# A change to a kernel

A Trainium2 kernel in raw Bass. Each change is traced through the code before it is run; then its result is given, and at the end why.

## The inputs

From the reference program:

~~~python
kernel_name = 'mk_vit_tower_d1_tok_img512_r4_0ab9c4'
~~~

The reference program's inputs, by name, type and shape:

~~~text
x: float32 [128, 3, 224, 224]
L0_tok_W: float32 [128, 2352]
L0_tok_b: float32 [128]
L0_tok_class_token: float32 [1, 128]
L0_tok_pos_embed: float32 [65, 128]
L0_attn_W_c: float32 [256, 128]
L0_ffn_ln_in_g: float32 [128]
L0_ffn_ln_in_b: float32 [128]
L0_ffn_router_w: float32 [128, 16]
L0_ffn_router_b: float32 [16]
L0_ffn_ew1: float32 [16, 128, 512]
L0_ffn_eb1: float32 [16, 512]
L0_ffn_ew2: float32 [16, 512, 128]
L0_ffn_eb2: float32 [16, 128]
L0_ffn_sw1: float32 [128, 256]
L0_ffn_sb1: float32 [256]
L0_ffn_sw2: float32 [256, 128]
L0_ffn_sb2: float32 [128]
L0_ffn_ff_ln_g: float32 [128]
L0_ffn_ff_ln_b: float32 [128]
L0_ffn_ff_w1: float32 [128, 512]
L0_ffn_ff_b1: float32 [512]
L0_ffn_ff_w2: float32 [512, 128]
L0_ffn_ff_b2: float32 [128]
~~~

## The kernel

This version passes the check below. Parts that the changes do not touch are left out, as marked.

~~~python
from contextlib import ExitStack
import numpy as np
import concourse.bass as bass
from concourse import mybir
F32 = mybir.dt.float32
F32R = mybir.dt.float32r
BF16 = mybir.dt.bfloat16
U32 = mybir.dt.uint32
I32 = mybir.dt.int32
ALU = mybir.AluOpType
ACT = mybir.ActivationFunctionType
AX = mybir.AxisListType
P = 128
D = 128
# ... lines 15 to 17 left out
KROWS = CH * PATCH
PATCH_TILES = BATCH * SEQ // P
TILES = PATCH_TILES + 1
GT = 4
GTOK = GT * P
GIMG = GTOK // SEQ
GROUPS = PATCH_TILES // GT
TOKENS = TILES * P
E, DH, DS = 16, 512, 256
EC, SC = DH // P, DS // P
TOPK = 2
TEMP = 0.7
SHARED = 0.25
EPS = 1e-5
EROWS = 256
EH = EROWS // P
CAP = -(-TOKENS // EROWS) * EROWS + EROWS
EXPERT_TILES = (TOKENS * TOPK + E * (EROWS - 1)) // EROWS
SPARE_TILES = EXPERT_TILES - TOKENS * TOPK // EROWS
ZROWS = E * CAP + SPARE_TILES * EROWS
MAIN = 21
BLOCKS = ((0, 32), (32, 64), (64, KROWS))
EXTRA = PATCH - MAIN
W_TILES = -(-MAIN // 4)
FOURTH = 96
DVE_GAPS = [(0, 0), (0, 2), (0, 4), (1, 4), (1, 6), (1, 0), (1, 2)]
POOL_GAPS = [(0, 1), (0, 3), (0, 5), (0, 6), (0, 7), (1, 3), (1, 5), (1, 7), (1, 1)]
# ... lines 45 to 50 stand in the diff
FILL, EARLY = 7, 12
assert EARLY % 2 == 0 and EARLY + 4 == GROUPS
SH_ORDER = list(range(GROUPS + 1))
C_ID, C_MASK, C_CLS, C_KEEP, C_IOTA, C_PREF, C_BASE, C_TILE = 0, 128, 192, 193, 194, 210, 338, 354
C_TOK, C_NONE = C_TILE + 1, C_TILE + 1 + TILES
C_CAP = C_NONE + 2
C_END = C_CAP + 2 * EH
ZW = D + 2
V_EB1, V_EB2 = 0, E * EC
V_SB1 = V_EB2 + E
V_SB2 = V_SB1 + SC
V_FB1 = V_SB2 + 1
V_FB2 = V_FB1 + EC
V_LG, V_LB, V_FG, V_FB, V_TB = V_FB2 + 1, V_FB2 + 2, V_FB2 + 3, V_FB2 + 4, V_FB2 + 5
V_END = V_TB + 1
# ... lines 66 to 82 left out
def build(nc, consts, x, tok_w, tok_b, cls_tok, pos, w_c, ln_g, ln_b, r_w, r_b, ew1, eb1, ew2, eb2,
          sw1, sb1, sw2, sb2, f_g, f_b, fw1, fb1, fw2, fb2, out):
    with ExitStack() as ctx:
        def sb(name, shape, dt=F32):
            return ctx.enter_context(nc.sbuf_tensor(name, shape, dt))
        def sem(name):
            return ctx.enter_context(nc.semaphore(name))
        def dram(name, shape, dt=F32):
            return nc.dram_tensor(name, shape, dt, kind="Internal").ap()
        z_rows = dram("z_rows", [ZROWS, ZW])
        y_tok = dram("y_tok", [TOPK * TOKENS + 2 * EROWS, D])
        r_dram = dram("r_dram", [P, TILES, D])
        ht_dram = dram("ht_dram", [P, TILES, P])
        cst = sb("cst", [P, C_END])
        ident = cst[:, C_ID:C_ID + P]
        mask = cst[:, C_MASK:C_MASK + SEQ]
        iota = cst[:, C_IOTA:C_IOTA + E]
        pref = sb("pref", [P, P], BF16)
        ones = sb("ones", [P, P], BF16)
        neghalf = sb("neghalf", [P, 2 * GT])
        spare = sb("spare", [P, 1])
        cols = sb("cols", [P, V_END])
# ... lines 105 to 111 stand in the diff
        hcls = sb("hcls", [P, D])
        vcls = sb("vcls", [P, D])
        ejb = sb("ejb", [P, EXPERT_TILES])
        w_all = sb("w_all", [P, TILES * TOPK])
        base = sb("base", [P, E])
        XCOLS = GIMG * NP * IMG
        XZ = XCOLS // 4
        region = sb("region", [P, 2 * XCOLS])
        xb = [region[:, u * XCOLS:(u + 1) * XCOLS] for u in range(2)]
        wnat = region[:, XCOLS:XCOLS + CH * PATCH * PATCH].rearrange("h (c y x) -> h c y x", c=CH, y=PATCH)
        wlaid = region[:, XCOLS + CH * PATCH * PATCH:XCOLS + CH * PATCH * PATCH + P * MAIN]\
            .rearrange("h (r s) -> h r s", s=MAIN)
        carved = [0]
        def carve(n):
            carved[0] += n
            assert carved[0] <= 2 * XCOLS
            return region[:, carved[0] - n:carved[0]]
        W = EC * P
# ... lines 130 to 132 left out
        assert carved[0] <= XCOLS
        shared_with_stage3 = carved[0]
        w1b = [carve(W) for _ in range(4)]
        w2b = [carve(W).rearrange("p (c d) -> p c d", c=EC) for _ in range(4)]
        eh_at = carved[0]
        ehT = [carve(EC * EROWS).rearrange("p (c r) -> p c r", c=EC) for _ in range(2)]
        zin = [carve(EH * ZW).rearrange("p (h d) -> p h d", h=EH) for _ in range(4)]
        h2T = [carve(EROWS) for _ in range(2)]
        yout = [carve(EH * D).rearrange("p (h d) -> p h d", h=EH) for _ in range(2)]
        fw1_t = carve(DH)
        fw2_t = carve(EC * D).rearrange("p (c d) -> p c d", c=EC)
        r_at = carved[0]
        r_res = carve(TILES * D)
        HT_LOW = (XCOLS - r_at) // GTOK
        sh_res = carve(TILES * D)
        carved[0] = shared_with_stage3
        moe = [carve(GT * D).rearrange("p (t d) -> p t d", t=GT) for _ in range(2)]
        z4 = carve(GT * D).rearrange("p (t d) -> p t d", t=GT)
        h4T = carve(GTOK)
        ffs = carve(EC * GTOK).rearrange("p (c r) -> p c r", c=EC)
        assert carved[0] <= eh_at
        carved[0] = eh_at
        gat = [carve(GT * TOPK * D).rearrange("p (t k d) -> p t k d", t=GT, k=TOPK) for _ in range(2)]
        assert 2 * GT * TOPK * D <= 2 * EC * EROWS + 4 * EH * ZW + 2 * EROWS + 2 * EH * D
# ... lines 157 to 164 stand in the diff
        wparts = sb("wparts", [P, 2 * DH + 2 * DS], F32R)
        h4h, h4l = (parts[:, i * GTOK:(i + 1) * GTOK] for i in (0, 2))
        hth, htl = ([parts[:, i * GTOK:(i + 1) * GTOK] for i in at] for at in ((4, 1), (5, 3)))
        fw1h, fw1l = (wparts[:, i * DH:(i + 1) * DH] for i in range(2))
        sw1h, sw1l = (wparts[:, 2 * DH + i * DS:2 * DH + (i + 1) * DS] for i in range(2))
        def tm(name):
            return sb(name, [P, GT, D])
        h = [tm(f"h{u}") for u in range(2)]
        xh = tm("xh")
        vp = tm("vp")
        fm = sb("fm", [P, 4 * GTOK])
        xT, aT, cT, hF = (fm[:, i * GTOK:(i + 1) * GTOK] for i in range(4))
        th = aT
        th3 = th.rearrange("p (t d) -> p t d", t=GT)
        xs = sb("xs", [P, GIMG, SEQ])
# ... lines 180 to 230 left out
        bank = [ctx.enter_context(nc.psum_tensor(f"bank{i}", [P, 512], F32)) for i in range(8)]
        def tiles_of(b, w=D):
            return bank[b][:, 0:GT * w].rearrange("p (t d) -> p t d", t=GT)
        pa = bank[0]
        t1, t2, s_ps, t3 = tiles_of(2), bank[3], tiles_of(4), bank[5]
        c_ps, w_ps, t5 = bank[5], bank[3], bank[3]
        SHU_BANK, SHD_BANK = (1, 6), (0, 2)
        TIN_BANK, TEJ_BANK = 7, 5
        H2_STEP = 3
        l_ps = bank[7][:, P:P + GT * E].rearrange("p (t e) -> p t e", t=GT)
        p_ps = bank[7][:, 0:(GT + 1) * E].rearrange("p (t e) -> p t e", t=GT + 1)
        w_laid, pads_zeroed = sem("w_laid"), sem("pads_zeroed")
        ld_id, ld_const, ld_w = sem("ld_id"), sem("ld_const"), sem("ld_w")
        memset_done, neghalf_set, dve_setup = sem("memset_done"), sem("neghalf_set"), sem("dve_setup")
        cls_var, cls_rstd, xcls_ready = sem("cls_var"), sem("cls_rstd"), sem("xcls_ready")
# ... lines 246 to 251 stand in the diff
        hF_ready, t1_done, h_ready = sem("hF_ready"), sem("t1_done"), sem("h_ready")
        var1_ready, rstd1_ready, xh_ready, vp_ready = sem("var1_ready"), sem("rstd1_ready"), sem("xh_ready"), sem("vp_ready")
        t2_done, xT_ready, s_done, smax_ready = sem("t2_done"), sem("xT_ready"), sem("s_done"), sem("smax_ready")
        e_ready, a_ready, t3_done, aT_ready = sem("e_ready"), sem("a_ready"), sem("t3_done"), sem("aT_ready")
        c_done, cT_ready, w_done, th_ready = sem("c_done"), sem("cT_ready"), sem("w_done"), sem("th_ready")
        var2_ready, rstd2_ready, z_ready = sem("var2_ready"), sem("rstd2_ready"), sem("z_ready")
        r_ready, t5_done, hT_ready, l_done = sem("r_ready"), sem("t5_done"), sem("hT_ready"), sem("l_done")
        rs_ready = sem("rs_ready")
        gate_ready, gexp_ready, m2_ready, p_done, pos_ready = (
            sem("gate_ready"), sem("gexp_ready"), sem("m2_ready"), sem("p_done"), sem("pos_ready"))
        dve_step = sem("dve_step")
        r_free, hT_free = sem("r_free"), sem("hT_free")
        z_free = [sem(f"z_free{u}") for u in range(2)]
        tab_step, tab_ready, spare_zeroed, tails_zeroed = sem("tab_step"), sem("tab_ready"), sem("spare_zeroed"), sem("tails_zeroed")
        tail_ready, ejb_done, ejt_ready, tej_done = sem("tail_ready"), sem("ejb_done"), sem("ejt_ready"), sem("tej_done")
# ... lines 267 to 295 left out
        def groups(eng, first, last, body):
            assert (last - first) % 2 == 0
            with eng.Fori(0, (last - first) // 2) as i:
                for j in range(first, first + 2):
                    body(i * 2 + j, j % 2, i + j // 2)
        def one(body, g):
            body(g, g % 2, g // 2)
        def plain(eng):
            eng.sem_inc(wait_carried, 1)
        def sh_tiles(i):
            return GT if SH_ORDER[i] < GROUPS else 1
        def ht_in(i):
            w = sh_tiles(i) * P
            return r_res[:, i * GTOK:i * GTOK + w] if i < EARLY else ht3[i % 2][:, 0:w]
        def col(n):
            return cols[:, n:n + 1]
        def half(k, u):
            return xb[k].rearrange("p (u t x) -> p u t x", u=HALVES, x=PATCH)[:, u]
        def block_parts(k, u, n):
            lo, hi = BLOCKS[n]
            buf = half(k, u)
            hi = lo + P - FOURTH
            return buf[FOURTH:P, :, n * EXTRA:(n + 1) * EXTRA], buf[lo:hi, :, MAIN:PATCH]
        def zero_gap(eng, g, b, done):
            w = XCOLS // GIMG
# ... lines 321 to 326 stand in the diff
            eng.wait_ge(tail_ready, 1)
            for n in range(0, E, 4):
                for row in row_numbers(eng, tail[0:1, n:n + 4]):
                    eng.dma_start(z_rows[bass.ds(row, EROWS)].rearrange("(p h) d -> p h d", p=P), zsrc)\
                       .then_inc(tails_zeroed, 16)
        block = ctx.enter_context(nc.Block())
        @block.sync
        def _(sp):
            def load_x(g, k, u):
                for b in range(u * HIMG, (u + 1) * HIMG):
                    if isinstance(g, int) and g < 2:
                        for eng_zeroed, order in ((gap_zeroed_dve, DVE_GAPS), (gap_zeroed_pool, POOL_GAPS)):
                            if (g, b) in order:
                                sp.wait_ge(eng_zeroed, order.index((g, b)) + 1)
                    dst = xb[k][0:KROWS].rearrange("p (b n w) -> p b n w", b=GIMG, n=NP)[:, b]
                    for c in range(CH):
# ... lines 343 to 349 stand in the diff
                sp.wait_ge(hT_ready, r + 1)
                sp.dma_start(ht_dram[:, bass.ds(tile, nt)],
                             hT[:, 0:nt * P].rearrange("p (t c) -> p t c", t=nt)).then_inc(hT_free, 16)
                sp.wait_ge(r_ready, r + 1)
                sp.dma_start(r_dram[:, bass.ds(tile, nt)], rr[:, 0:nt]).then_inc(r_free, 16)
            sp.dma_start(cst[:, :], consts).then_inc(ld_id, 16)
            sp.dma_start(wnat, tok_w.rearrange("h (c y x) -> h c y x", c=CH, y=PATCH)).then_inc(ld_w, 16)
            load_x(0, 0, 0)
            load_x(0, 0, 1)
            load_x(1, 1, 0)
            load_x(1, 1, 1)
            def step(g, k, h, nt=GT):
                reload_x(g + 2, k, 0)
                stores(g - 1, 1 - k, h - 1 + k, nt)
                reload_x(g + 2, k, 1)
            reload_x(2, 0, 0)
            reload_x(2, 0, 1)
            step(1, 1, 0, nt=1)
            for g in range(2, GROUPS - 2):
                one(step, g)
            def load_ht(i):
                q, nt = SH_ORDER[i], sh_tiles(i)
                sp.wait_ge(hT_free, 16 * (q + 2) if nt == GT else 16)
                if i >= EARLY + 2:
                    sp.wait_ge(htl_ready, i - 1)
                sp.dma_start(ht_in(i).rearrange("p (t c) -> p t c", t=nt),
                             ht_dram[:, q * GT:q * GT + nt]).then_inc(ht_loaded[i], 16)
            sp.wait_ge(xact_ready, units_before(GROUPS - 1, 0))
            for dst, src in ((sw1_t, sw1), (sw2_t, sw2.rearrange("(c p) d -> p c d", p=P)),
                             (sbq[:, :], sb2.partition_broadcast(P))):
                sp.dma_start(dst, src).then_inc(sh_loaded, 16)
            for i in range(HT_LOW):
                load_ht(i)
            one(stores, GROUPS - 3)
            sp.wait_ge(memset_done, 1)
            for s in range(2, SPARE_TILES):
                at = E * CAP + s * EROWS
                sp.dma_start(z_rows[at:at + EROWS].rearrange("(p h) d -> p h d", p=P), zsrc).then_inc(spare_zeroed, 16)
            sp.wait_ge(xact_ready, units_before(GROUPS, 0))
            for i in range(HT_LOW, EARLY):
                load_ht(i)
            one(stores, GROUPS - 2)
            sp.wait_ge(xunit_used, units_before(GROUPS, 0))
            sp.dma_start(eb2_rows, eb2.rearrange("e d -> (e d)").partition_broadcast(P)).then_inc(eb2_loaded, 16)
            one(stores, GROUPS - 1)
            one(stores, GROUPS)
            zero_tails(sp)
            def expert_weights(j, n):
                ex = sp.value_load(ejc[0:1, bass.ds(j, 1)], min_val=0, max_val=E - 1)
                sp.wait_ge(w1l_ready, j - 3) if n >= 4 else None
                sp.dma_start(w1b[n % 4], ew1[bass.ds(ex, 1)].rearrange("o d h -> d (o h)")).then_inc(w1_loaded[n % 4], 16)
                sp.wait_ge(down_done, j - 3) if n >= 4 else None
                sp.dma_start(w2b[n % 4], ew2[bass.ds(ex, 1)].rearrange("o (c p) d -> p (o c) d", p=P))\
                  .then_inc(w2_loaded[n % 4], 16)
            def first_row(j):
                return sp.value_load(rowj[0:1, bass.ds(j, 1)], min_val=0, max_val=ZROWS - EROWS)
            def expert_rows(j, n, row=None):
                row = first_row(j) if row is None else row
                sp.wait_ge(dstf_ready, j - 3) if n >= 4 else None
                sp.dma_start(zin[n % 4], z_rows[bass.ds(row, EROWS)].rearrange("(p h) d -> p h d", p=P))\
# ... lines 410 to 451 left out
            def load_gat(q, k, nt=GT):
                if not (isinstance(q, int) and q < 2):
# ... lines 454 to 468 left out
            groups(sp, 0, GROUPS - 4, step3)
# ... lines 470 to 475 left out
        def _(act):
            loads = [(vecs[V_EB1:V_EB2], eb1.rearrange("e (c p) -> (e c) p", p=P)),
                     (vecs[V_EB2:V_SB1], eb2), (vecs[V_SB1:V_SB2], sb1.rearrange("(c p) -> c p", p=P)),
                     (vecs[V_SB2:V_FB1], sb2.unsqueeze(0)), (vecs[V_FB1:V_FB2], fb1.rearrange("(c p) -> c p", p=P)),
                     (vecs[V_FB2:V_LG], fb2.unsqueeze(0)), (vecs[V_LG:V_LB], ln_g.unsqueeze(0)),
                     (vecs[V_LB:V_FG], ln_b.unsqueeze(0)), (vecs[V_FG:V_FB], f_g.unsqueeze(0)),
                     (vecs[V_FB:V_TB], f_b.unsqueeze(0)), (vecs[V_TB:V_END], tok_b.unsqueeze(0)),
                     (pos_t[0:SEQ], pos[1:SEQ + 1]), (pos_t[SEQ:P], pos[1:SEQ + 1]),
                     (hcls[:, :], cls_tok[0].partition_broadcast(P)), (pos0, pos[0].partition_broadcast(P)),
                     (wc[:, :, :], w_c.rearrange("(k f) o -> f k o", k=2)), (rw[:, :], r_w),
                     (rb[:, :], r_b.partition_broadcast(P))]
            assert len(loads) == N_LOADS
            for dst, src in loads:
                act.dma_start(dst, src).then_inc(ld_const, 16)
            act.wait_ge(ld_w, 16)
            act.wait_ge(pads_zeroed, 1)
            for c in range(1, CH):
                act.activation(wlaid[:, c:KROWS:CH], wnat[:, c, :, 0:MAIN], ACT.Copy).then_inc(w_laid, 1)
# ... lines 494 to 511 stand in the diff
                        ins = act.activation(xlast[:, :], src[:, :, MAIN - 1], ACT.Copy)
                    ins.then_inc(xact_ready, 1)
            def take_patch(g):
                act.wait_ge(xunit_used, units_before(g, HALVES))
                act.activation(hF[:, :], pa[:, :], ACT.Identity, bias=col(V_TB)).then_inc(hF_ready, 1)
            def take_x(g):
                act.wait_ge(t2_done, g + 1)
                act.activation(xT, t2[:, :], ACT.Copy)
                act.activation(xs[:, :, 0:SEQ - 1], t2[:, :].rearrange("p (i s) -> p i s", s=SEQ)[:, :, 0:SEQ - 1],
                               ACT.Copy).then_inc(xT_ready, 1)
            def take_z(g, k, h, nt=GT):
                if not (isinstance(g, int) and g == 0):
                    act.wait_ge(hT_free, g * 16)
                act.wait_ge(t5_done, g + 1)
                act.activation(hT[:, 0:nt * P], t5[:, 0:nt * P], ACT.Identity, scale=col(V_LG), bias=col(V_LB))\
                   .then_inc(hT_ready, 1)
            def take_r(g, k, h, nt=GT):
                if not (isinstance(g, int) and g == 0):
# ... lines 530 to 540 left out
            def take_a(g):
                act.wait_ge(t3_done, g + 1)
                act.activation(aT[:, :], t3[:, :], ACT.Copy).then_inc(aT_ready, 1)
            def take_c(g):
                act.wait_ge(c_done, g + 1)
                act.activation(cT[:, :], c_ps[:, :], ACT.Copy).then_inc(cT_ready, 1)
# ... lines 547 to 549 left out
            def ht_high(i):
# ... lines 551 to 554 left out
                act.activation(hth[i % 2][:, 0:w], ht_in(i), ACT.Copy).then_inc(hth_ready, 1)
            def sh_silu(i):
                w = sh_tiles(i) * P
                for c in range(SC):
# ... lines 559 to 561 left out
                    act.activation(shs[i % 2][:, c, 0:w], bank[SHU_BANK[c]][:, 0:w], ACT.Silu, bias=col(V_SB1 + c))\
# ... lines 563 to 568 left out
            def body(g, k, h, ahead=2, nt=GT, fill=False):
                def high(lo, hi):
                    if ahead:
                        copy_units(g + 1, 1 - k, lo, hi)
                def high_next(lo, hi):
                    if ahead > 1:
                        copy_units(g + 2, k, lo, hi)
                high(4, 5)
                if fill:
                    shared(0)
                    shared(1)
                take_x(g)
                high(5, 7)
                if fill:
                    shared(2)
# ... lines 584 to 589 stand in the diff
                high(9, 10)
                if fill:
# ... lines 592 to 598 stand in the diff
                route_b(g, nt)
                if ahead:
                    take_patch(g + 1)
                high_next(0, 1)
                take_w(g + 1)
                high_next(1, 4)
            copy_units(0, 0, 0, UNITS)
            act.wait_ge(setup_t, 1)
            act.activation(cols[:, :], bank[7][:, 0:V_END], ACT.Copy).then_inc(cols_ready, 1)
            act.wait_ge(setup_t, 2)
            act.activation(xclsT, bank[7][:, P:2 * P], ACT.Copy).then_inc(xclsT_ready, 1)
            act.activation(xs[:, :, SEQ - 1], bank[7][:, P:P + GIMG], ACT.Copy)
            act.wait_ge(cols_ready, 1)
            take_w(0, 1)
            copy_units(0, 0, UNITS, HALVES * UNITS)
# ... lines 614 to 617 left out
            groups(act, 1, GROUPS - 3, body)
            one(body, GROUPS - 3)
            body(GROUPS - 2, 0, GROUPS // 2 - 1, ahead=1)
# ... lines 621 to 623 left out
            body(GROUPS - 1, 1, GROUPS // 2 - 1, ahead=0, fill=True)
            shared(5)
            shared(6)
            one(take_z, GROUPS)
            one(take_r, GROUPS)
# ... lines 629 to 634 left out
            def take_in(j, n):
                act.wait_ge(h2l_ready, j - 1) if n > 1 else None
                act.wait_ge(tin_done, j + 1)
                act.activation(h2T[n % 2], bank[TIN_BANK][:, 0:EROWS], ACT.Identity, scale=col(V_LG), bias=col(V_LB))\
                   .then_inc(h2T_ready, 1)
            def silus(j, n, ahead=True):
                if ahead:
# ... lines 642 to 644 left out
                for c in range(EC):
                    act.wait_ge(up_done, j * EC + c + 1)
                    act.activation(ehT[n % 2][:, c], bank[1 + c][:, 0:EROWS], ACT.Silu, bias=bias[c])\
# ... lines 648 to 659 left out
            for j in range(EXPERT_TILES - 4, EXPERT_TILES):
                silus(j, j, ahead=j + 1 < EXPERT_TILES)
            def silu3(n, b, dst, bias, w):
                act.wait_ge(u_done, n + 1)
                act.activation(dst[:, 0:w], bank[b][:, 0:w], ACT.Silu, bias=bias).then_inc(u_used, 1)
            def z_in(q, nt=GT):
                act.wait_ge(tz_done, q + 1)
                act.activation(h4T[:, 0:nt * P], bank[5][:, 0:nt * P], ACT.Identity, scale=col(V_FG), bias=col(V_FB))
                act.activation(h4h[:, 0:nt * P], bank[5][:, 0:nt * P], ACT.Identity, scale=col(V_FG), bias=col(V_FB))\
                   .then_inc(h4T_ready, 1)
            def z_norm(q, k, nt=GT):
                act.wait_ge(nmr_ready, q + 1)
                if not (isinstance(q, int) and q == 0):
# ... lines 673 to 694 left out
            groups(act, 0, GROUPS - 2, step3)
            one(step3, GROUPS - 2)
            step3(GROUPS - 1, 1, GROUPS // 2 - 1, z1=1)
            step3(GROUPS, 0, GROUPS // 2, z1=0, now=1)
        @block.gpsimd
        def _(pool):
            pool.memset(neghalf[:, :], -0.5).then_inc(neghalf_set, 1)
            pool.wait_ge(neghalf_set, 1)
            for n in range(8):
                zero_gap(pool, *POOL_GAPS[n], gap_zeroed_pool)
            pool.wait_ge(wp_t, W_TILES)
            zero_gap(pool, *POOL_GAPS[8], gap_zeroed_pool)
            pool.wait_ge(gap_zeroed_pool, len(POOL_GAPS))
            def rstd(var_ready, n, dst, var, ready):
                pool.wait_ge(var_ready, n)
                pool.tensor_tensor(dst, var, neghalf[:, 0:var.shape[1]], ALU.pow).then_inc(ready, 1)
            pool.wait_ge(memset_done, 1)
            for u in range(2):
# ... lines 713 to 718 stand in the diff
                plain(pool)
                for t in range(first, nt):
                    for s in range(TOPK):
# ... lines 722 to 737 stand in the diff
            scatter(GROUPS, 0)
            def store_y(j, n):
                pool.wait_ge(yout_ready, j + 1)
                plain(pool)
                for i in range(EH):
                    pool.indirect_dma_start(y_tok, bass.IndirectOffsetOnAxis(dsti[n % 2][:, i:i + 1], 0),
                                            yout[n % 2][:, i], None).then_inc(y_free[n % 2], 16)
            store_y(0, 0)
            store_y(1, 1)
            with pool.Fori(1, EXPERT_TILES // 2) as i:
                for n in range(2):
                    store_y(i * 2 + n, n)
            def norms3(q, k, h, nt=GT):
                if not (isinstance(q, int) and q == 0):
                    pool.wait_ge(z4_ready, q)
# ... lines 753 to 756 left out
            for q in range(2):
                one(norms3, q)
            groups(pool, 2, GROUPS, norms3)
            norms3(GROUPS, 0, 0, 1)
        @block.vector
        def _(dve):
            def move_block(g, k, h, u, n):
# ... lines 764 to 766 left out
                dve.tensor_copy(dst, src).then_inc(block_moved, 1)
# ... lines 768 to 774 left out
            for buf in (var1, var2):
                dve.memset(buf[:, :], 1.0)
# ... lines 777 to 779 left out
            dve.wait_ge(pads_zeroed, 1)
            dve.wait_ge(ld_w, 16)
            dve.tensor_copy(wlaid[:, 0:KROWS:CH], wnat[:, 0, :, 0:MAIN]).then_inc(w_laid, 1)
            for j, (lo, hi) in enumerate(BLOCKS):
                for c in range(CH):
                    first = lo + (c - lo) % CH
                    rows = len(range(first, hi, CH))
                    y = (first - c) // CH
                    at = FOURTH + first - lo
                    dve.tensor_copy(wlaid[:, at:at + CH * (rows - 1) + 1:CH, j * EXTRA:(j + 1) * EXTRA],
                                    wnat[:, c, y:y + rows, MAIN:PATCH]).then_inc(w_laid, 1)
            zero_gap(dve, *DVE_GAPS[3], gap_zeroed_dve)
            zero_gap(dve, *DVE_GAPS[4], gap_zeroed_dve)
            dve.wait_ge(w_laid, CH + CH * len(BLOCKS))
            zero_gap(dve, *DVE_GAPS[5], gap_zeroed_dve)
# ... lines 795 to 800 stand in the diff
            n = [0]
            def link(ins):
                n[0] += 1
                ins.then_inc(dve_setup, 1)
            def settle():
                dve.wait_ge(dve_setup, n[0])
            link(dve.tensor_copy(pref[:, :], cst[:, C_PREF:C_PREF + P]))
            link(dve.tensor_copy(base[:, :], cst[:, C_BASE:C_BASE + E]))
            link(dve.tensor_tensor(hcls[:, :], hcls[:, :], pos0, ALU.mult))
            settle()
            link(dve.bn_stats(st[:, 0], hcls[:, :]))
            settle()
            link(dve.bn_aggr(mv[:, 0], st[:, 0]))
            settle()
            dve.tensor_scalar(var1[:, 0:1], mv[:, 0, 1:2], EPS, None, ALU.add).then_inc(cls_var, 1)
            dve.wait_ge(cls_rstd, 1)
            dve.tensor_scalar(xcls, hcls[:, :], mv[:, 0, 0:1], rstd1[:, 0:1], ALU.subtract, ALU.mult)\
# ... lines 818 to 830 left out
            def normalise(dst, src, mv, scale, nt):
                for t in range(nt):
                    ins = dve.tensor_scalar(dst[:, t, 0:D], src[:, t], mv[:, t, 0:1], scale[:, t:t + 1],
                                            ALU.subtract, ALU.mult)
# ... lines 835 to 840 left out
            def shared_weights():
# ... lines 842 to 846 left out
                dve.tensor_tensor(sw1l, sw1_t, sw1h, ALU.subtract).then_inc(sw_parts, 1)
            def ht_low(i):
                w = sh_tiles(i) * P
                dve.wait_ge(hth_ready, i + 1)
                dve.tensor_tensor(htl[i % 2][:, 0:w], ht_in(i), hth[i % 2][:, 0:w], ALU.subtract).then_inc(htl_ready, 1)
# ... lines 852 to 859 left out
            def body(r, k, h_, nt=GT, attn=True, ahead=2, fill=False):
# ... lines 861 to 870 left out
                def move(n):
                    if ahead:
                        move_block(r + 1, 1 - k, h_ + k, 1, n)
                def move_next(n):
                    if ahead > 1:
# ... lines 876 to 888 left out
                if not (isinstance(r, int) and r == 0):
# ... lines 890 to 901 left out
                if attn:
# ... lines 903 to 908 left out
                    dve.tensor_tensor(s_t[:, :, :], s_t[:, :, :], bc(mx[:, :].unsqueeze(2), [P, GT, SEQ]),
                                      ALU.subtract).then_inc(smax_ready, 1)
# ... lines 911 to 936 left out
                if ahead > 1:
# ... lines 938 to 958 left out
                dve.tensor_tensor(d18[:, 0:nt, 0:E], lg[:, 0:nt], bc(top, [P, nt, E]), ALU.subtract)
                dve.tensor_tensor(d18[:, 0:nt, E:E + TOPK], m8[:, 0:nt, 0:TOPK], bc(top, [P, nt, TOPK]),
                                  ALU.subtract).then_inc(gate_ready, 1)
# ... lines 962 to 988 left out
                assert m[0] == A_STEPS * attn + R_STEPS, m[0]
            for g, u in ((0, 1), (1, 0)):
                for j in range(len(BLOCKS)):
                    move_block(g, g, 0, u, j)
            body(0, 0, 0, nt=1)
            groups(dve, 1, GROUPS - 3, body)
            one(body, GROUPS - 3)
            body(GROUPS - 2, 0, GROUPS // 2 - 1, ahead=1)
# ... lines 997 to 999 left out
            body(GROUPS - 1, 1, GROUPS // 2 - 1, ahead=0, fill=True)
            sh_rows(3)
            body(GROUPS, 0, GROUPS // 2, attn=False, ahead=0)
# ... lines 1003 to 1010 left out
            tlink(dve.tensor_tensor(cnt[:, :], base[:, :], ebase, ALU.subtract))
            tlink(dve.tensor_scalar(cnti[:, :], cnt[:, :], float(EROWS - 1), None, ALU.add))
            tlink(dve.tensor_scalar(nti[:, :], cnti[:, :], EROWS.bit_length() - 1, None, ALU.arith_shift_right))
# ... lines 1014 to 1019 left out
            tlink(dve.tensor_scalar(tj[:, :], tj[:, :], cst[:, C_TILE:C_TILE + 1], float(-EROWS), ALU.subtract, ALU.mult))
# ... lines 1021 to 1025 left out
            tlink(dve.tensor_scalar(ejc[:, :], bank[TEJ_BANK][0:1, 0:EXPERT_TILES], float(E - 1), None, ALU.min))
            dve.tensor_copy(rowj[:, :], bank[TEJ_BANK][0:1, P:P + EXPERT_TILES]).then_inc(tab_ready, 1)
            dve.wait_ge(ejb_done, 1)
            tlink(dve.tensor_copy(ejb[:, :], bank[7][:, 0:EXPERT_TILES]))
# ... lines 1030 to 1034 left out
            def rows_out(j, n, h_):
# ... lines 1036 to 1043 left out
                dve.tensor_tensor(yout[n % 2], bank[5 + n % 2][:, 0:EROWS].rearrange("p (h d) -> p h d", h=EH),
                                  bc(bias.unsqueeze(1), [P, EH, D]), ALU.add).then_inc(yout_ready, 1)
            def split_w1(j, n, h):
# ... lines 1047 to 1050 left out
                dve.tensor_tensor(w1l[n % 2], w1b[n % 4], w1h[n % 2], ALU.subtract).then_inc(w1l_ready, 1)
            def split_rows(j, n):
# ... lines 1053 to 1059 left out
                dve.tensor_tensor(h2l[n % 2], h2T[n % 2], h2h[n % 2], ALU.subtract).then_inc(h2l_ready, 1)
            def step2(j, n, q=0):
                static = isinstance(j, int)
# ... lines 1063 to 1078 left out
            dve.tensor_tensor(fw1l, fw1_t, fw1h, ALU.subtract).then_inc(fw_parts, 1)
# ... lines 1080 to 1105 left out
            def mix(q, k, h_, nt=GT):
                dve.wait_ge(gat_loaded[k], h_ * 16 + 16)
                if not (isinstance(q, int) and q < 2):
# ... lines 1109 to 1117 left out
            def step_of(q, at):
                dve.wait_ge(dve_step3, q * DVE_STEPS3 + at)
            def norm(q, nt=GT):
                if not (isinstance(q, int) and q == 0):
# ... lines 1122 to 1133 left out
            def h4_low(q, nt=GT):
                dve.wait_ge(h4T_ready, q + 1)
                dve.tensor_tensor(h4l[:, 0:nt * P], h4T[:, 0:nt * P], h4h[:, 0:nt * P], ALU.subtract).then_inc(h4l_ready, 1)
# ... lines 1137 to 1171 left out
            groups(dve, 1, GROUPS - 3, step3)
            step3(GROUPS - 3, 1, GROUPS // 2 - 2)
            step3(GROUPS - 2, 0, GROUPS // 2 - 1, m2=1)
            step3(GROUPS - 1, 1, GROUPS // 2 - 1, m1=1, m2=0)
            step3(GROUPS, 0, GROUPS // 2, m1=0, m2=0)
            out3(GROUPS, 0, 1)
        @block.tensor
        def _(pe):
            pe.wait_ge(ld_id, 16)
            pe.wait_ge(memset_done, 1)
            pe.wait_ge(w_laid, CH + CH * len(BLOCKS))
            for s in range(MAIN):
                ins = pe.transpose(bank[s // 4][:, (s % 4) * P:(s % 4 + 1) * P], wlaid[:, :, s], ident)
                if s % 4 == 3 or s == MAIN - 1:
                    ins.then_inc(wp_t, 1)
# ... lines 1187 to 1197 stand in the diff
                    ins = pe.transpose(dst(t), src(t), ident)
                ins.then_inc(done, 1)
            def scores(g):
                pe.wait_ge(xT_ready, g + 1)
                pe.wait_ge(dve_step, g * DVE_STEPS + H2_STEP)
                for t in range(GT):
                    ins = pe.matmul(s_ps[:, t], xT[:, t * P:(t + 1) * P],
                                    xs[:, 2 * t:2 * t + 2].rearrange("p i s -> p (i s)"), start=True, stop=True)
                ins.then_inc(s_done, 1)
            def context(g):
                pe.wait_ge(vp_ready, g + 1)
                pe.wait_ge(aT_ready, g + 1)
                for t in range(GT):
                    ins = pe.matmul(c_ps[:, t * P:(t + 1) * P], vp[:, t], aT[:, t * P:(t + 1) * P], start=True, stop=True)
                ins.then_inc(c_done, 1)
# ... lines 1213 to 1232 left out
            def sh_up(i):
# ... lines 1234 to 1236 left out
                for c in range(SC):
                    if i > 0:
                        pe.wait_ge(shu_used, SC * (i - 1) + c + 1)
                    for n, (wt, v) in enumerate(terms):
                        ins = pe.matmul(bank[SHU_BANK[c]][:, 0:w], wt[:, c * P:(c + 1) * P], v[i % 2][:, 0:w],
                                        start=n == 0, stop=n == len(terms) - 1)
                    ins.then_inc(shu_done, 1)
            def sh_down(i):
# ... lines 1245 to 1247 left out
                for t in range(sh_tiles(i)):
                    for c in range(SC):
                        ins = pe.matmul(bank[SHD_BANK[i % 2]][:, t * P:(t + 1) * P], shs[i % 2][:, c, t * P:(t + 1) * P],
# ... lines 1251 to 1256 left out
            def body(g, k, h, ahead=True, nt=GT, fill=False):
                def patches(lo, hi):
                    if ahead:
# ... lines 1260 to 1282 left out
                    sh_up(3)
                    sh_down(2)
                pe.wait_ge(a_ready, g + 1)
                transposes(lambda t: t3[:, t * P:(t + 1) * P], lambda t: a_bd[:, t], GT, t3_done)
                patches(8, 9)
                if fill:
                    sh_up(4)
                context(g)
                t_zz(g, k, nt)
                patches(9, 10)
                if fill:
                    sh_down(3)
                gates(g, k, nt)
                patches(10, 12)
                project(xT, 1, True)
# ... lines 1298 to 1305 stand in the diff
            pe.wait_ge(cols_ready, 1)
            pe.wait_ge(xcls_ready, 1)
            pe.transpose(bank[7][:, P:2 * P], xcls, ident).then_inc(setup_t, 1)
            patch(0, 5, 6)
            pe.wait_ge(xclsT_ready, 1)
            pe.matmul(w_ps[:, 0:P], xclsT, wc[:, 1], start=True, stop=True).then_inc(w_done, 1)
            patch(0, UNITS, HALVES * UNITS)
            body(0, 0, 0, nt=1)
            groups(pe, 1, GROUPS - 1, body)
            body(GROUPS - 1, 1, GROUPS // 2 - 1, ahead=False, fill=True)
            sh_up(5)
            sh_down(4)
            sh_up(6)
            t_zz(GROUPS, 0)
            sh_down(5)
# ... lines 1321 to 1326 left out
            for c in range(2):
                ins = pe.transpose(bank[TEJ_BANK][0:1, c * P:(c + 1) * P], ejt[:, c:c + 1], ident)
            ins.then_inc(tej_done, 1)
            pe.matmul(bank[7][:, 0:EXPERT_TILES], ones[:, :], ejd[:, :], start=True, stop=True).then_inc(ejb_done, 1)
# ... lines 1331 to 1334 left out
            def t_in(j, n, h):
# ... lines 1336 to 1338 left out
                for i in range(EH):
                    ins = pe.transpose(bank[TIN_BANK][:, i * P:(i + 1) * P], zin[n % 4][:, i, 0:D], ident)
                ins.then_inc(tin_done, 1)
            def up(j, n, h):
# ... lines 1343 to 1345 left out
                for c in range(EC):
                    if n > 0:
                        pe.wait_ge(eh_ready, j * EC + (c + 1 - EC))
                    for i, (w, v) in enumerate(terms):
                        ins = pe.matmul(bank[1 + c][:, 0:EROWS], w[n % 2][:, c * P:(c + 1) * P], v[n % 2],
                                        start=i == 0, stop=i == len(terms) - 1)
                    ins.then_inc(up_done, 1)
            def down(j, n, h):
# ... lines 1354 to 1357 left out
                for i in range(EH):
                    for c in range(EC):
                        ins = pe.matmul(bank[5 + n % 2][:, i * P:(i + 1) * P], ehT[n % 2][:, c, i * P:(i + 1) * P],
                                        w2b[n % 4][:, c], start=c == 0, stop=c == EC - 1)
                ins.then_inc(down_done, 1)
            def step2(j, n, h, first=0):
                if not (isinstance(j, int) and j + 1 >= EXPERT_TILES):
                    t_in(j + 1, n + 1, h + (n % 4 + 1) // 4)
                if not (isinstance(j, int) and j >= EXPERT_TILES):
                    up(j, n, h)
                if n - 1 >= first and not (isinstance(j, int) and j > EXPERT_TILES):
# ... lines 1369 to 1383 left out
            def t_z(q, nt=GT):
                pe.wait_ge(z4_ready, q + 1)
                transposes(lambda t: bank[5][:, t * P:(t + 1) * P], lambda t: z4[:, t], nt, tz_done)
            def ff_up(q, nt=GT):
                pe.wait_ge(h4l_ready, q + 1)
                for c in range(EC):
                    in_parts(bank[FF_BANK[c]][:, 0:nt * P], c, ((fw1h, h4h), (fw1h, h4l), (fw1l, h4h)), nt)
            def ff_down(q, k, lo, hi, nt=GT):
                if lo == 0 and not (isinstance(q, int) and q == 0):
                    pe.wait_ge(out_ready, q)
                for c in range(lo, hi):
                    pe.wait_ge(u_used, q * EC + c + 1)
                    for t in range(nt):
                        ins = pe.matmul(bank[FFD_BANK[k]][:, t * P:(t + 1) * P], ffs[:, c, t * P:(t + 1) * P], fw2_t[:, c],
# ... lines 1398 to 1417 left out
            groups(pe, 1, GROUPS - 1, step3)
# ... lines 1419 to 1439 left out
~~~

## The check

Each version is built for the chip and then run in the instruction-level simulator with its race detector on. The run must end, and the outputs must be finite and agree with the reference within bounds. A version can fail by a data race, a semaphore race, a deadlock, NaN or inf, wrong values, a read of memory that it has not written, or a refusal by the build. The simulator fills memory that was never written with NaN and refuses most reads of bytes that still belong to an earlier tile.

## Change 1, to the kernel above

~~~diff
--- before.py
+++ after.py
@@ -45,6 +45,8 @@
 assert MAIN == len(BLOCKS) * EXTRA and MAIN % 4 == 1
 QUADS = MAIN // 4
 UNITS = QUADS + 1
+SPLIT = QUADS - 1
+COPIED = UNITS - 1
 HALVES = 2
 HTOK, HIMG = GTOK // HALVES, GIMG // HALVES
 N_LOADS = 18
@@ -105,7 +107,7 @@
         sbq = sb("sbq", [P, D])
         fbq = sb("fbq", [P, D])
         pos_t = sb("pos_t", [P, D])
-        wp = sb("wp", [P, MAIN, D])
+        wp = sb("wp", [P, MAIN - 4, D])
         wc = sb("wc", [P, 2, D])
         rw = sb("rw", [P, E])
         rb = sb("rb", [P, E])
@@ -157,8 +159,13 @@
         parts = sb("parts", [P, 4 * W + 4 * EROWS], F32R)
         w1h, w1l = ([parts[:, (2 * c + u) * W:(2 * c + u + 1) * W] for u in range(2)] for c in range(2))
         h2h, h2l = ([parts[:, 4 * W + (2 * c + u) * EROWS:4 * W + (2 * c + u + 1) * EROWS] for u in range(2)] for c in range(2))
-        xf = sb("xf", [P, QUADS * 4 * HTOK])
-        xquad = [xf[:, u * 4 * HTOK:(u + 1) * 4 * HTOK].rearrange("p (q t j) -> p q t j", q=2, j=2) for u in range(QUADS)]
+        def quad(buf, u):
+            return buf[:, u * 4 * HTOK:(u + 1) * 4 * HTOK].rearrange("p (q t j) -> p q t j", q=2, j=2)
+        xf = sb("xf", [P, SPLIT * 4 * HTOK])
+        xquad = [quad(xf, u) for u in range(SPLIT)]
+        xhi, xlo = quad(parts, 0), quad(parts, 1)
+        wph, wpl = (parts[:, (16 + 4 * i) * P:(20 + 4 * i) * P].rearrange("p (s h) -> p s h", s=4) for i in range(2))
+        assert 8 * HTOK == 16 * P and 24 * P == 4 * W + 4 * EROWS
         xlast = sb("xlast", [P, HTOK])
         eb2_rows = xf[:, 0:E * D]
         shs = [xf[:, E * D + u * SC * GTOK:E * D + (u + 1) * SC * GTOK].rearrange("p (c r) -> p c r", c=SC) for u in range(2)]
@@ -246,6 +253,7 @@
         setup_t, wp_t = sem("setup_t"), sem("wp_t")
         cols_ready, xclsT_ready = sem("cols_ready"), sem("xclsT_ready")
         xact_ready, block_moved, xunit_used = sem("xact_ready"), sem("block_moved"), sem("xunit_used")
+        xhi_ready, xlo_ready, wph_ready, wpl_ready = sem("xhi_ready"), sem("xlo_ready"), sem("wph_ready"), sem("wpl_ready")
         gap_zeroed_dve, gap_zeroed_pool = sem("gap_zeroed_dve"), sem("gap_zeroed_pool")
         wp_ready = sem("wp_ready")
         x_loaded = [[sem(f"x_loaded{k}{u}") for u in range(HALVES)] for k in range(2)]
@@ -321,6 +329,16 @@
             eng.memset(xb[g][2 * 32:FOURTH, b * w:(b + 1) * w], 0.0).then_inc(done, 1)
         def units_before(g, u):
             return g * (HALVES * UNITS) + u * UNITS
+        def copied_before(g, u):
+            return g * (HALVES * COPIED) + u * COPIED
+        def halves_before(g, u):
+            return g * HALVES + u
+        def split_pixels(k, u):
+            return half(k, u)[:, :, 4 * SPLIT:4 * SPLIT + 4].rearrange("p t (q j) -> p t q j", j=2)
+        def low_part(eng, g, k, u):
+            eng.wait_ge(xhi_ready, halves_before(g, u) + 1)
+            eng.tensor_tensor(xlo.rearrange("p q t j -> p t q j"), split_pixels(k, u),
+                              xhi.rearrange("p q t j -> p t q j"), ALU.subtract).then_inc(xlo_ready, 1)
         def row_numbers(eng, src):
             return nc.values_load_multi_w_load_instructions(src, engines=[eng.engine], min_val=0, max_val=ZROWS - EROWS)[1]
         def zero_tails(eng):
@@ -343,7 +361,8 @@
                         src = x[bass.ds(g * GIMG + b, 1), c].rearrange("o (n y) w -> y (o n) w", y=PATCH)
                         sp.dma_start(dst[c:KROWS:CH], src).then_inc(x_loaded[k][u], 16)
             def reload_x(g, k, u):
-                sp.wait_ge(xact_ready, units_before(g - 2, u + 1))
+                sp.wait_ge(xact_ready, copied_before(g - 2, u + 1))
+                sp.wait_ge(xlo_ready, halves_before(g - 2, u + 1))
                 load_x(g, k, u)
             def stores(r, k, h, nt=GT):
                 tile = r * GT - GT if nt == GT else PATCH_TILES
@@ -494,18 +513,30 @@
             for b in range(W_TILES):
                 n = min(4, MAIN - 4 * b)
                 act.wait_ge(wp_t, b + 1)
-                act.activation(wp[:, 4 * b:4 * b + n].rearrange("p x h -> p (x h)"), bank[b][:, 0:n * P], ACT.Copy)\
+                if b == SPLIT:
+                    act.activation(wph.rearrange("p s h -> p (s h)"), bank[b][:, 0:n * P], ACT.Copy).then_inc(wph_ready, 1)
+                    continue
+                at = 4 * b if b < SPLIT else 4 * b - 4
+                act.activation(wp[:, at:at + n].rearrange("p x h -> p (x h)"), bank[b][:, 0:n * P], ACT.Copy)\
                    .then_inc(wp_ready, 1)
+            def copy_high(g, k, u):
+                act.wait_ge(block_moved, g * (HALVES * len(BLOCKS)) + (u + 1) * len(BLOCKS))
+                if u > 0 or not (isinstance(g, int) and g == 0):
+                    act.wait_ge(xunit_used, units_before(g, u - 1) + (SPLIT + 1))
+                act.activation(xhi.rearrange("p q t j -> p t q j"), split_pixels(k, u), ACT.Copy).then_inc(xhi_ready, 1)
             def copy_units(g, k, lo, hi):
                 for n in range(lo, hi):
                     u, i = divmod(n, UNITS)
+                    if i == SPLIT:
+                        copy_high(g, k, u)
+                        continue
                     for j in range(len(BLOCKS)):
                         if 4 * i <= j * EXTRA < 4 * i + 4:
                             act.wait_ge(block_moved, g * (HALVES * len(BLOCKS)) + (u * len(BLOCKS) + j + 1))
                     if n >= UNITS or not (isinstance(g, int) and g == 0):
                         act.wait_ge(xunit_used, units_before(g, u - 1) + (i + 1))
                     src = half(k, u)
-                    if i < QUADS:
+                    if i < SPLIT:
                         ins = act.activation(xquad[i].rearrange("p q t j -> p t q j"),
                                              src[:, :, 4 * i:4 * i + 4].rearrange("p t (q j) -> p t q j", j=2), ACT.Copy)
                     else:
@@ -584,6 +615,7 @@
                     exp_table()
                 take_s(g)
                 high(7, 9)
+                high(10, 11)
                 if fill:
                     shared(3)
                 take_a(g)
@@ -592,7 +624,7 @@
                     shared(4)
                 take_c(g)
                 take_z(g, k, h, nt)
-                high(10, 12)
+                high(11, 12)
                 take_r(g, k, h, nt)
                 if fill:
                     exp_table()
@@ -713,6 +745,8 @@
                 at = E * CAP + u * EROWS
                 pool.dma_start(z_rows[at:at + EROWS].rearrange("(p h) d -> p h d", p=P), zsrc).then_inc(z_free[u], 16)
             rstd(cls_var, 1, rstd1[:, 0:1], var1[:, 0:1], cls_rstd)
+            for u in range(HALVES):
+                low_part(pool, 0, 0, u)
             def scatter(r, k, nt=GT, first=0):
                 pool.wait_ge(z_ready, r + 1)
                 pool.wait_ge(pos_ready, r + 1)
@@ -722,16 +756,25 @@
                         n = t * TOPK + s
                         pool.indirect_dma_start(z_rows, bass.IndirectOffsetOnAxis(posg[k][:, n:n + 1], 0),
                                                 z[k][:, t], None).then_inc(z_free[k], 16)
-            def norms(g):
+            def norms(g, k, ahead=True):
                 rstd(var1_ready, g + 1, rstd1[:, :], var1[:, :], rstd1_ready)
+                if ahead:
+                    low_part(pool, g + 1, 1 - k, 0)
                 rstd(var2_ready, g + 1, rstd2[:, :], var2[:, :], rstd2_ready)
             def step(g, k, h):
-                norms(g)
-                scatter(g - 1, 1 - k)
-            norms(0)
-            norms(1)
+                norms(g, k)
+                scatter(g - 1, 1 - k, 2)
+                low_part(pool, g + 1, 1 - k, 1)
+                scatter(g - 1, 1 - k, GT, 2)
+            norms(0, 0)
+            low_part(pool, 1, 1, 1)
+            norms(1, 1)
+            low_part(pool, 2, 0, 1)
             scatter(0, 0, 1)
-            groups(pool, 2, GROUPS, step)
+            groups(pool, 2, GROUPS - 2, step)
+            one(step, GROUPS - 2)
+            norms(GROUPS - 1, 1, ahead=False)
+            scatter(GROUPS - 2, 0)
             scatter(GROUPS - 1, 1, 1)
             rstd(var2_ready, GROUPS + 1, rstd2[:, :], var2[:, :], rstd2_ready)
             scatter(GROUPS - 1, 1, GT, 1)
@@ -795,6 +838,9 @@
             for j in range(len(BLOCKS)):
                 move_block(0, 0, 0, 0, j)
             dve.wait_ge(wp_t, W_TILES)
+            dve.wait_ge(wph_ready, 1)
+            dve.tensor_tensor(wpl.rearrange("p s h -> p (s h)"), bank[SPLIT][:, :], wph.rearrange("p s h -> p (s h)"),
+                              ALU.subtract).then_inc(wpl_ready, 1)
             zero_gap(dve, *DVE_GAPS[6], gap_zeroed_dve)
             dve.wait_ge(ld_id, 16)
             dve.wait_ge(ld_const, 16 * N_LOADS)
@@ -1187,11 +1233,17 @@
             def patch(g, lo, hi):
                 for n in range(lo, hi):
                     u, i = divmod(n, UNITS)
-                    pe.wait_ge(xact_ready, units_before(g, u) + (i + 1))
                     out_cols = pa[:, u * HTOK:(u + 1) * HTOK]
-                    for s in range(4 * i, min(4 * i + 4, MAIN)):
-                        cols_in = xquad[i][:, s % 4 // 2, :, s % 2] if i < QUADS else xlast[:, :]
-                        ins = pe.matmul(out_cols, wp[:, s], cols_in, start=s == 0, stop=s == MAIN - 1)
+                    if i == SPLIT:
+                        pe.wait_ge(xlo_ready, halves_before(g, u) + 1)
+                        for s in range(4):
+                            for w, v in ((wph, xhi), (wph, xlo), (wpl, xhi)):
+                                ins = pe.matmul(out_cols, w[:, s], v[:, s // 2, :, s % 2], start=False, stop=False)
+                    else:
+                        pe.wait_ge(xact_ready, copied_before(g, u) + min(i, COPIED - 1) + 1)
+                        for s in range(4 * i, min(4 * i + 4, MAIN)):
+                            cols_in = xquad[i][:, s % 4 // 2, :, s % 2] if i < SPLIT else xlast[:, :]
+                            ins = pe.matmul(out_cols, wp[:, min(s, MAIN - 5)], cols_in, start=s == 0, stop=s == MAIN - 1)
                     ins.then_inc(xunit_used, 1)
             def transposes(dst, src, nt, done):
                 for t in range(nt):
@@ -1298,8 +1350,9 @@
                 ranks(g, nt)
                 pe.wait_ge(cT_ready, g + 1)
                 project(cT, 0, False).then_inc(w_done, 1)
-            pe.wait_ge(wp_ready, W_TILES)
+            pe.wait_ge(wp_ready, W_TILES - 1)
             patch(0, 0, 4)
+            pe.wait_ge(wpl_ready, 1)
             pe.wait_ge(ld_const, 16 * N_LOADS)
             pe.transpose(bank[7][:, 0:V_END], vecs, ident[0:V_END, 0:V_END]).then_inc(setup_t, 1)
             patch(0, 4, 5)
~~~

### Trace

1. The hunks in order.
   - Constants: `SPLIT = QUADS - 1`, `COPIED = UNITS - 1`.
   - `wp` shrinks from 21 to 17 slots.
   - `xf` drops to `SPLIT * 4 * HTOK` columns; `xhi`, `xlo`, `wph`, `wpl` are laid over `parts`.
   - Four semaphores are added.
   - Helpers are added: `copied_before`, `halves_before`, `split_pixels`, `low_part`.
   - `reload_x` waits on `copied_before` of `xact_ready` and on `xlo_ready`.
   - ACT: the weight copy of bank 4 goes to `wph`; `copy_high` replaces unit 4 of each half; unit 10 moves ahead of `take_a`.
   - Pool: `low_part` is woven into `norms` and `step`.
   - DVE: `wpl` is computed from bank 4.
   - PE: `patch` handles unit 4 with three products per slot; the `wp_ready` count drops by one; a `wpl_ready` wait is added.

2. Numbers. `EARLY = 12` and `EARLY + 4 == GROUPS` give GROUPS = 16. MAIN = 21 gives EXTRA = 7, QUADS = 5, UNITS = 6, SPLIT = 4, COPIED = 5, W_TILES = 6. GTOK = 512, HTOK = 256, W = 512, EROWS = 256.

3. Do the overlays fit? `parts` has 4*512 + 4*256 = 3072 columns. `xhi` is 0..1024, `xlo` 1024..2048, `wph` 2048..2560, `wpl` 2560..3072, so the assert `24 * P == 4 * W + 4 * EROWS` holds. `xf` has 4096 columns; `eb2_rows` takes 0..2048 and `shs` 2048..3072 and 3072..4096, which ends exactly at the bound.

4. Is `parts` taken over while patches still read it? `hth[0]` is 2048..2560, the bytes of `wph`; `htl[0]` is `wpl`; `hth[1]` falls in `xhi`; `htl[1]` falls in `xlo`. The writers are the ACT `ht_high` and the DVE `ht_low`, the latter behind `hth_ready`. ACT's body(14) runs `take_patch(15)`, which waits `xunit_used >= units_before(15, HALVES)` = 192, the last patch matmul. Any ACT copy after that body is ordered; calls in lines 621 to 623 come after it too.

5. Weight slots. `b` = 0..3 go to `wp` slots 0..15, `b` = 4 to `wph`, and `b` = 5 to slot 16 with n = 1. `patch` reads `wp[:, min(s, 16)]`: s = 20 reads slot 16 and s = 0..15 their own. `wp_ready` reaches 5 = W_TILES - 1. `wpl` is written after `wph_ready`, and PE's `wait_ge(wpl_ready, 1)` precedes `patch(0, 4, 5)`. ACT's read of bank 4 completes before DVE's starts, by the same `wph_ready` wait, so those two reads cannot collide.

6. Accumulation: s = 0 has start, unit 4 has `start=False, stop=False`, and s = 20 has stop. `wph`, `wpl`, `xhi` and `xlo` are all F32R, so the operands of those matmuls match. The bank collects all terms after one clear of the bits.

7. Reuse of `xhi`: for g = 1, u = 0, `copy_high` waits `xunit_used >= units_before(1, -1) + 5` = 6 + 5 = 11, which is unit 10 of group 0, the last reader of the former contents. For u = 1 it waits 12 + 5 = 17, unit 4 of group 1. `xlo` is written only after `xhi_ready`, and so after the same readers. `split_pixels` reads columns 16..19, covered by block 2, and `copy_high` waits for all three blocks. This is closed.

8. Can Pool block PE? PE body(g) needs `xlo` of g+1, half 1. Pool's step(g) supplies it after `norms(g)` and a partial scatter of g-1. Row group r with full tiles stores at `r * GT - GT`, so `var2` of g depends on the w of the previous attention group, finished in PE body(g-1). No cycle shows there. The scatter halves issue t = 0, 1 and then 2, 3, so the `z_free` total is unchanged.

9. Other consumers of `xact_ready`. Its increment now comes only from the non-SPLIT units: `if i == SPLIT: copy_high(g, k, u); continue` skips `ins.then_inc(xact_ready, 1)`, and `copy_high` increments `xhi_ready`. So it rises by 5 per half and 10 per group, where it formerly rose by 12. `reload_x` was converted: for g = 2, u = 0 it waits 5. PE's `patch` was converted: unit 5 waits `copied_before + 5`. Are all the waits converted?

10. SP also has, after its step loop and outside every hunk, `sp.wait_ge(xact_ready, units_before(GROUPS - 1, 0))`, and later `sp.wait_ge(xact_ready, units_before(GROUPS, 0))`. `units_before` is unchanged: g * 12 + u * 6. The thresholds are 15 * 12 = 180 and 16 * 12 = 192.

11. Could the count reach 180? Groups 0..15 are copied once each, with 10 increments per group, so the final value is 160. Formerly the final value was 16 * 12 = 192, matching the second threshold exactly, so no hidden extra increments feed it. Even after every patch copy, 160 < 180.

12. Consequence: SP stops there for ever. Everything after it on that queue is never issued: the loads of `sw1_t`, `sw2_t` and `sbq`, `load_ht`, `one(stores, GROUPS - 3)`, `zero_tails`, and the expert loads. `stores(13)` carries `hT_free` and `r_free`; ACT's `take_z(14)` waits `hT_free >= 14 * 16`, which needs that store. The jam spreads to ACT, then to PE and DVE. No other path raises the semaphore.

13. Remaining places: `high(10, 11)` before `take_a` waits unit 4 of g+1's first half on PE. Where PE issues that unit in the body is left out (1260 to 1282), so it is not judged. The `eb2_rows` wait uses `xunit_used`, which still counts 12 per group, since `ins.then_inc(xunit_used, 1)` runs for unit 4 too.

14. Weighing: the buffer overlays and the handshakes for `xhi`/`xlo` close by their waits, and no race is found earlier on the printed lines. The unconverted SP wait for 180 on a semaphore that tops out at 160 blocks on every schedule. The forecast is a run that never ends, with SP parked at that wait near group 13.

Verdict before the run: it deadlocks (chance of passing: 3 in 100).

### Result

The version deadlocked.

~~~text
DeadlockException: Deadlock detected!
simulate(): machine quiescent with 24 timeline(s) still parked — deadlock:
  Core 0: ACT waits for SP, SP waits for ACT.
  The program has branches, so an instruction said to be still to come may never run.
  Core 0: ACT is stuck at I-2015 (EventSemaphore, just before kernel.py:557): hT_free (Sem163) is 208 and must be >= 224. SP I-579 (DMACopy, kernel.py:370) would add 16, but comes 9 instructions after I-563, where SP is stuck; 3 more instructions would add to it.
  Core 0: SP is stuck at I-563 (DMACopy, kernel.py:399): xact_ready (Sem115) is 159 and must be >= 180. ACT I-2018 (Activation, kernel.py:543) would add 1, but comes 2 instructions after I-2015, where ACT is stuck.
  C
~~~

## Trying a fix

Steps 10 to 12 found this: SP I-563 is parked at xact_ready 159 of 180, while ACT I-2015 lacks hT_free 224. Both SP waits after the step loop need copied_before, plus xlo_ready at halves_before, because low_part also reads the region that the following loads overwrite.

~~~diff
--- before.py
+++ after.py
@@ -394,5 +394,6 @@
                 sp.dma_start(ht_in(i).rearrange("p (t c) -> p t c", t=nt),
                              ht_dram[:, q * GT:q * GT + nt]).then_inc(ht_loaded[i], 16)
-            sp.wait_ge(xact_ready, units_before(GROUPS - 1, 0))
+            sp.wait_ge(xact_ready, copied_before(GROUPS - 1, 0))
+            sp.wait_ge(xlo_ready, halves_before(GROUPS - 1, 0))
             for dst, src in ((sw1_t, sw1), (sw2_t, sw2.rearrange("(c p) d -> p c d", p=P)),
                              (sbq[:, :], sb2.partition_broadcast(P))):
@@ -405,5 +406,6 @@
                 at = E * CAP + s * EROWS
                 sp.dma_start(z_rows[at:at + EROWS].rearrange("(p h) d -> p h d", p=P), zsrc).then_inc(spare_zeroed, 16)
-            sp.wait_ge(xact_ready, units_before(GROUPS, 0))
+            sp.wait_ge(xact_ready, copied_before(GROUPS, 0))
+            sp.wait_ge(xlo_ready, halves_before(GROUPS, 0))
             for i in range(HT_LOW, EARLY):
                 load_ht(i)
~~~

The thresholds become 150 and 160 for xact_ready, both reachable, and 30 and 32 for xlo_ready, the counts after groups 14 and 15. stores(13) can then release take_z(14), and Pool's low_part(15, 1) needs nothing that SP issues after the second wait. The remaining risk is a left-out reader or wait on the reused parts columns in the tail, which the deadlock may have hidden. That risk is smaller than the evidence for the cure. Chance of passing: 85 in 100.

The patched version passed the check.

The run confirms the patch, in the simulator only: the patched version was not run on a chip. It cures the fault and gives up no part of the change. No run tested the `xlo_ready` waits, or either pair of lines, alone. The forecast's claim that `low_part(15, 1)` needs nothing SP issues after the second wait rests partly on left-out DVE lines; the pass bears it out for the simulator.

## Why change 1 failed

The rule is counter arithmetic from the code: a wait can pass only if its threshold lies within the total of the increments. Before the change each copied unit raised `xact_ready`, so `units_before` fitted and the waits covered ACT's reads of the split pixels.

A chip would hang as well: the Trainium skill's page on debugging hangs lists unsatisfiable semaphore waits as a cause (not run).

The trace in hindsight. The trace's forecast was right; steps 9 to 12 hold and decided it. Step 8's link from `var2` to that w rests on left-out lines (its end in PE's `body` is printed), and step 13 leaves the order of PE's units open. The patched version keeps those hunks unchanged, so its run shows, in the simulator, that neither place blocks; it does not prove the link itself. It also agrees with the checks of steps 3 to 7. No second fault showed.

To carry over. When a change removes increments from a semaphore, recount every wait on it, on every engine and outside the edited hunks, against the new final total, and see which event each wait must still cover.
